# A change to a kernel

A Trainium2 kernel in raw Bass. Each change is traced through the code before it is run; then its result is given, and at the end why.

## The inputs

From the reference program:

~~~python
kernel_name = 'mk_xattn_ffn_d4_seqx_r4_a3c9ac'
~~~

The reference program's inputs, by name, type and shape:

~~~text
x: float32 [1, 2048, 256]
ctx_768: float32 [1, 1601, 192]
mask_BxS2_bf1: bool [1, 1601]
L0_xattn_Wq: float32 [256, 256]
L0_xattn_bq: float32 [256]
L0_xattn_Wkv: float32 [512, 192]
L0_xattn_bkv: float32 [512]
L0_xattn_Wo: float32 [256, 256]
L0_xattn_bo: float32 [256]
L0_ffn_gate_weight: float32 [16, 256]
L0_ffn_expert_up: float32 [16, 256, 128]
L0_ffn_expert_down: float32 [16, 128, 256]
L0_ffn_shared_up: float32 [256, 512]
L0_ffn_shared_down: float32 [512, 256]
L1_xattn_wq: float32 [256, 256]
L1_xattn_bq: float32 [256]
L1_xattn_wk: float32 [192, 256]
L1_xattn_bk: float32 [256]
L1_xattn_wv: float32 [192, 256]
L1_xattn_bv: float32 [256]
L1_xattn_wo: float32 [256, 256]
L1_xattn_bo: float32 [256]
L1_ffn_router_w: float32 [8, 256]
L1_ffn_w1: float32 [8, 1024, 256]
L1_ffn_b1: float32 [8, 1024]
L1_ffn_w2: float32 [8, 256, 1024]
L1_ffn_b2: float32 [8, 256]
L2_xattn_Wq: float32 [256, 256]
L2_xattn_bq: float32 [256]
L2_xattn_Wk: float32 [256, 192]
L2_xattn_bk: float32 [256]
L2_xattn_Wv: float32 [256, 192]
L2_xattn_bv: float32 [256]
L2_xattn_Wo: float32 [256, 256]
L2_xattn_bo: float32 [256]
L2_ffn_Wg: float32 [256, 8]
L2_ffn_bg: float32 [8]
L2_ffn_We: float32 [8, 256, 256]
L2_ffn_be: float32 [8, 256]
L3_xattn_Wq: float32 [256, 256]
L3_xattn_Wk: float32 [192, 256]
L3_xattn_Wv: float32 [192, 256]
L3_xattn_Wo: float32 [256, 256]
L3_ffn_router_w: float32 [256, 16]
L3_ffn_router_b: float32 [16]
L3_ffn_w_gate: float32 [16, 256, 352]
L3_ffn_w_up: float32 [16, 256, 352]
L3_ffn_w_down: float32 [16, 352, 256]
L3_ffn_sw_gate: float32 [256, 352]
L3_ffn_sw_up: float32 [256, 352]
L3_ffn_sw_down: float32 [352, 256]
~~~

## The kernel

This version passes the check below. Parts that the changes do not touch are left out, as marked.

~~~python
import concourse.bass as bass
from concourse import mybir
from contextlib import ExitStack
T, D, S, DC = 2048, 256, 1601, 192
P = 128
NT = T // P
Q = 512
NQ = T // Q
TPQ = Q // P
NK = (S + P - 1) // P
KREM = S - (NK - 1) * P
NG = 4
# ... lines 13 to 31 left out
class Count:
    def __init__(self, sem, n=0):
        self.sem, self.n, self.it, self.per, self.first = sem, n, None, 0, 0
    def loop(self, it, first, per):
        self.it, self.first, self.per, self.start = it, first, per, self.n
# ... lines 37 to 39 left out
    def step(self, more=1):
        self.n += more
    def at(self, back=0):
        v = self.n - back
        assert v > 0, self.sem
        return v if self.it is None or self.per == 0 else (self.it - self.first) * self.per + v
# ... lines 46 to 48 left out
def side_schedule(g, hpg, first, last, queries=False):
# ... lines 50 to 54 left out
    early = [("max", (g + 2) % NG, u, c) for u in range(half) for c in range(4)] if nxt2 else []
    jobs = late + early[:6] + ([("turn", (g + 1) % NG)] if nxt1 else []) + early[6:]
    spread = NK if nxt2 else NK - 3
    cut = chunk_of(len(jobs), spread) + [len(jobs)] * (NK - spread)
    slots = [jobs[cut[k]:cut[k + 1]] for k in range(NK)]
    if g == 0 and not first:
        for i in range(TPQ // 2):
            slots[8 + 2 * i].append(("out", i))
    if g == 0 and first and queries:
# ... lines 64 to 72 left out
def early_jobs(L, hpg):
    at = {0: dict(aggr=20, root=21, norm=22, turn=24, query=26, split=28, first=33, per=2),
          2: dict(aggr=16, root=17, norm=18, turn=20, query=22, split=25, first=30, per=3)}[L]
    jobs, slots = side_prologue(hpg), {}
    for n, job in enumerate(jobs):
        slots.setdefault(at["first"] + n // at["per"], []).append(job)
# ... lines 79 to 85 left out
def projection_order(L, part):
    keys, values = [("key", u) for u in range(8)], [("value", v) for v in range(NK)]
# ... lines 88 to 93 left out
LATE_VALUES = {1: range(4, 7), 2: range(7, 10), 3: range(10, NK)}
# ... lines 95 to 99 left out
        self.last, self.n = [None, None], 0
    def take(self, kind):
        buf, before = self.n % 2, self.last[self.n % 2]
# ... lines 103 to 105 left out
        self.last[buf] = (self.counts[kind].sem, self.counts[kind].n,
                          self.landed[kind][buf].sem, self.landed[kind][buf].n)
        return buf, before
def build(nc, A, out):
# ... lines 110 to 120 left out
    with ctx:
        def sb(name, shape, dt=f32, stack=ctx):
            return stack.enter_context(nc.sbuf_tensor(name, shape, dt))
        def sem(name):
            return ctx.enter_context(nc.semaphore(name))
        X = sb("x_res", [P, NT, D])
# ... lines 127 to 130 left out
        mask_u8 = sb("mask_u8", [P, NK], u8)
        mask_col = sb("mask_col", [P, NK])
# ... lines 133 to 144 left out
        stat = sb("stat", [P, NT, 6])
        mv = sb("mv", [P, NT, 2])
        rstd = sb("rstd", [P, NT])
        shift = sb("shift", [P, NT])
        WQ = sb("wq", [P, 2, D])
        BQ = sb("bq", [P, 2])
        BQS = sb("bq_scaled", [P, 2])
        WK0 = sb("wk0", [P, D])
        WK1 = sb("wk1", [DC - P + 1, D])
        WV0 = sb("wv0", [P, D])
        WV1 = sb("wv1", [DC - P + 1, D])
        WO = sb("wo", [P, NG // 2, D])
        BO = sb("bo", [P, D])
        first = ExitStack()
        with first:
            mask_row_u8 = sb("mask_row_u8", [1, S], u8, first)
        att = ExitStack()
        with att:
            PR = [sb(f"probs{i}", [P, 2, Q], f32, att) for i in range(4)]
            OS = [sb(f"o_sum{i}", [P, Q], f32, att) for i in range(2)]
            RD = sb("recip", [P, 16], f32, att)
            DEN = [sb(f"row_sum{i}", [32, 64], f32, att) for i in range(2)]
            RDX = [sb(f"recip_wide{i}", [P, Q], f32, att) for i in range(2)]
            OT = sb("o_t", [P, NG // 2, Q], f32, att)
            KS = sb("k_stack", [100, 16, S], bf16, att)
            V = sb("v", [P, NK, 512], f32, att)
            QS = [sb(f"q_stack{i}", [100, 4, Q], bf16, att) for i in range(4)]
            MX4 = [sb(f"mx4_{i}", [P, 16, 4], f32, att) for i in range(2)]
            MX = [sb(f"mx{i}", [P, 16], f32, att) for i in range(2)]
            MN = sb("m_neg", [16, P], f32, att)
            MR = sb("m_rest", [16, P], f32, att)
            MP = sb("m_part", [16, 4, P], bf16, att)
            QK = [sb(f"qk{i}", [P, Q], f32, att) for i in range(2)]
            QP = [sb(f"qk_part{i}", [P, 3, Q], bf16, att) for i in range(2)]
            XNC = sb("xn_chunk", [P, TPQ, D], f32, att)
# ... lines 180 to 186 stand in the diff
        tab, rows_tab = ExitStack(), ExitStack()
        small, dense, routing, all_l1 = ExitStack(), ExitStack(), ExitStack(), ExitStack()
        def routing_buffers(tag, stack):
            b = dict(zip("prob sel masked".split(),
                         [sb(f"{n}_{tag}", [P, NT, 16], f32, stack) for n in "prob sel masked".split()]))
            b["turned"] = sb(f"turned_{tag}", [P, 2 * NT * 16], f32, stack)
            b["rank"], b["within"] = (b["turned"][:, i * NT * 16:(i + 1) * NT * 16].rearrange("p (t e) -> p t e", e=16)
                                      for i in range(2))
            if tag == "s":
                b["t4"] = [sb(f"t4_{tag}_{i}", [P, NT, 4], f32, stack) for i in range(6)]
            b["r1"] = sb(f"r1_{tag}", [P, NT], f32, stack)
            b["big"] = [sb(f"big_{tag}_{i}", [P, 16, 16], f32, stack) for i in range(2)]
            return b
        with tab:
            comb = sb("comb", [P, NT, 20], f32, tab)
            first_place = sb("first_place", [P, 16], f32, tab)
            B2 = sb("b2", [8, D], f32, tab)
            count_up = sb("count_up", [P, P], f32, tab)
            with small:
                WUS = [sb(f"w_up_s{i}", [P, 1024], f32, small) for i in range(2)]
                silu_ffn = ExitStack()
                with silu_ffn:
                    HTS = [sb(f"h_t_s{i}", [P, 1, Q], f32, silu_ffn) for i in range(2)]
                combT_small = sb("comb_t_s", [8, T], f32, small)
                routing_small = routing_buffers("s", small)
            rows_tab.__enter__()
            B2B = sb("b2_all", [P, 8 * D], f32, rows_tab)
            NE = sb("expert_tiles", [P, 8], f32, rows_tab)
            EB = sb("expert_begin", [P, 8], f32, rows_tab)
            EE = sb("expert_end", [P, 8], f32, rows_tab)
            TF = sb("tile_expert", [P, TILES], f32, rows_tab)
            TE = sb("tile_expert_i", [P, TILES], i32, rows_tab)
            TM = sb("tile_match", [P, TILES], f32, rows_tab)
# ... lines 220 to 273 left out
        s_xn = sem("s_xn")
# ... lines 275 to 300 left out
        s_pr = sem("s_pr")
# ... lines 302 to 311 left out
        s_sf = sem("s_sf")
# ... lines 313 to 369 left out
        def key_rows(k):
            return P if k < NK - 1 else KREM
# ... lines 372 to 380 left out
        def _(sp):
# ... lines 382 to 500 left out
            sp.dma_start(X[:, 0:TPQ, :], x_chunks[0]).then_inc(s_x0, 16)
# ... lines 502 to 504 left out
            for c in range(1, NQ):
                sp.dma_start(X[:, c * TPQ:(c + 1) * TPQ, :], x_chunks[c]).then_inc(s_in, 16)
# ... lines 507 to 524 left out
            sp.dma_start(mask_u8[:, 0:NK - 1], A["mask"][:, 0:P * (NK - 1)].rearrange("a (k p) -> p (a k)", p=P),
                         allow_slow_non_contiguous=True).then_inc(s_mask, 16)
            sp.dma_start(mask_u8[0:KREM, NK - 1:NK], A["mask"][:, P * (NK - 1):S].rearrange("a p -> p a"),
# ... lines 528 to 545 left out
            for L in range(4):
# ... lines 547 to 562 left out
                pairs = NK * a["hpg"] // 2
                def iteration(it, first, last):
                    for g in range(NG):
                        if not (first and g == 0):
                            pv.step(pairs)
                        if not (last and g > 0):
                            if not (first and g == 0):
                                sp.wait_ge(s_pv, pv.at())
                            if first:
                                wait_landed(qd)
                            load_queries(L, (it, 3) if g == 0 else (it + 1, g - 1), (g + 3) % 4)
                        if not (first and g == 0):
                            os_.step()
                            move_row_sums()
                            spread_reciprocals()
                        if L in AHEAD and first and g == 0:
                            for d in range(1, 3):
                                for m in range(2):
                                    store_query_parts(d, m)
                        if not (last and g == NG - 1):
                            store_max_rows(L, (g + 1) % NG)
                        if L in AHEAD and first and g == 0:
                            for m in range(2):
                                store_query_parts(3, m)
                iteration(0, True, False)
                for it in range(1, NQ - 1):
                    iteration(it, False, False)
                iteration(NQ - 1, False, True)
# ... lines 591 to 602 left out
                def store_normalized():
                    for c in range(NQ):
                        sp.wait_ge(s_xn, (NQ + 1) * L + c + 2)
                        sp.dma_start(x_rows.rearrange("(c t p) d -> c p t d", t=TPQ, p=P)[c],
                                     XN[:, c * TPQ:(c + 1) * TPQ, :]).then_inc(s_px, 16)
# ... lines 608 to 620 left out
                    def at(name):
                        return A[name][bass.ds(e, 1)].rearrange("a p x -> (a p) x")
# ... lines 623 to 659 left out
                elif L == 1:
# ... lines 661 to 685 left out
                else:
# ... lines 687 to 701 left out
                    def store_result(c):
                        sp.wait_ge(s_ix, ix0[L] + 2 * TPQ * (c + 1))
                        sp.dma_start(out.rearrange("(c t p) d -> c p t d", t=TPQ, p=P)[c],
                                     X[:, c * TPQ:(c + 1) * TPQ, :]).then_inc(s_out, 16)
# ... lines 706 to 717 left out
        def _(pool):
# ... lines 719 to 727 left out
            def normalize_chunk(d, into):
                for i in range(TPQ):
                    t = d * TPQ + i
                    last = pool.tensor_scalar(into[:, i, :], X[:, t, :], mv[:, t, 0:1], rstd[:, t:t + 1],
                                              ALU.subtract, ALU.mult)
                last.then_inc(s_xp, 1)
            def link(ins):
                n[0] += 1
                ins.then_inc(s_const, 1)
                pool.wait_ge(s_const, n[0])
            def masks():
                pool.wait_ge(s_mask, 3 * 16)
                link(pool.memset(mask_col[:], 0.0))
                for r, lo, hi in ((P, 0, NK - 1), (KREM, NK - 1, NK)):
                    link(pool.tensor_copy(mask_col[0:r, lo:hi], mask_u8[0:r, lo:hi]))
                    link(pool.tensor_scalar(mask_col[0:r, lo:hi], mask_col[0:r, lo:hi], 1.0, -MASKED,
                                            ALU.subtract, ALU.mult))
                link(pool.tensor_scalar(mask_row, mask_row_u8[:], 1.0, -MASKED, ALU.subtract, ALU.mult))
# ... lines 746 to 749 left out
            def split(qk, qp_, n, done):
                link(pool.tensor_tensor(qk[:, 0:n], qk[:, 0:n], qp_[:, 0, 0:n], ALU.subtract))
                link(pool.tensor_copy(qp_[:, 1, 0:n], qk[:, 0:n]))
                pool.tensor_tensor(qp_[:, 2, 0:n], qk[:, 0:n], qp_[:, 1, 0:n], ALU.subtract).then_inc(done, 1)
# ... lines 754 to 785 left out
            for L in range(4):
# ... lines 787 to 803 left out
                def divide_sums(g):
# ... lines 805 to 807 left out
                    if g % 2 == 0:
                        pool.tensor_tensor(pair, OS[0][:], RDX[0][:], ALU.mult).then_inc(s_ot, 1)
                    else:
                        link(pool.tensor_tensor(OS[1][:], OS[1][:], RDX[1][:], ALU.mult))
                        pool.tensor_tensor(pair, pair, OS[1][:], ALU.add).then_inc(s_ot, 1)
                def split_max_rows():
# ... lines 814 to 819 left out
                    link(pool.tensor_tensor(rest, neg, MP[0:4 * hpg, 1, :], ALU.subtract))
                    link(pool.tensor_copy(MP[0:4 * hpg, 2, :], rest))
                    pool.tensor_tensor(MP[0:4 * hpg, 3, :], rest, MP[0:4 * hpg, 2, :], ALU.subtract).then_inc(s_mp, 1)
# ... lines 823 to 846 left out
                if L < 3:
                    wa.step(16 * 5)
                    pool.wait_ge(s_wa, wa.at())
                    pool.wait_ge(s_xn, NQ * L + L + 1)
                    pool.wait_ge(s_xp, (NQ - 1) * (L + 1))
                    pool.wait_ge(s_const, n[0])
                    for t in range(NT):
                        last = pool.tensor_tensor(X[:, t, :], X[:, t, :], BO[:], ALU.add)
# ... lines 855 to 926 left out
                elif L == 3:
# ... lines 928 to 949 left out
        def _(act):
# ... lines 951 to 966 left out
            def root(lo=0, hi=NT):
                stat_c.step()
                act.wait_ge(s_stat, stat_c.at())
                act.activation(rstd[:, lo:hi], mv[:, lo:hi, 1], ACT.Sqrt).then_inc(s_std, 1)
# ... lines 971 to 1028 left out
            def normalize_ahead():
                act.wait_ge(s_rs, rs.at())
                for d in range(1, NQ):
                    for i in range(TPQ):
                        t = d * TPQ + i
                        last = act.activation(XNQ[d][:, i, :], X[:, t, :], ACT.Identity,
                                              bias=shift[:, t:t + 1], scale=rstd[:, t:t + 1])
                    last.then_inc(s_xp, 1)
            def early_part(at, n):
                if n == at["root"]:
                    root(0, TPQ)
# ... lines 1040 to 1044 left out
            for L in range(4):
# ... lines 1046 to 1050 left out
                if L == 0:
                    root(0, TPQ)
# ... lines 1053 to 1060 left out
                    root(TPQ, NT)
# ... lines 1062 to 1071 left out
                    xt.step()
                    act.wait_ge(s_xt, xt.at())
                    for half in range(2):
                        act.activation(xnT[:, half, d * Q:(d + 1) * Q], PS[:, half, :], ACT.Copy).then_inc(s_xtc, 1)
                    for m in range(2):
                        qj.step()
                        act.wait_ge(s_qj, qj.at())
                        buf = take("query")
                        for dst in (QK[buf][:], QP[buf][:, 0, :]):
                            last = act.activation(dst, PS[:, 2 + m, :], ACT.Identity, bias=BQS[:, m:m + 1], scale=scale)
                        last.then_inc(s_qe, 1)
                    if L == 0:
                        for n in LATE_VALUES[d]:
                            copy_values(0, n)
                pair = [0]
                def exps(k):
                    r = key_rows(k)
                    bias = mask_col if L == 3 else None
                    for j in range(npair):
                        b = pair[0] % 2
                        sc.step()
                        act.wait_ge(s_sc, sc.at())
                        if pv.n > 3:
                            act.wait_ge(s_pv, pv.at(3))
                        pv.step()
                        act.activation(PR[pair[0] % 4][0:r, :, :], PS[0:r, 2 * b:2 * b + 2, :], ACT.Exp,
                                       bias=mask_col[0:r, k:k + 1] if L == 3 else zero_col[0:r, :],
                                       scale=1.0).then_inc(s_pr, 1)
                        pair[0] += 1
                def copy_sums(g):
                    o.step(NK * npair)
                    act.wait_ge(s_pv, o.at())
                    if ot.n > 1:
# ... lines 1105 to 1112 stand in the diff
                                copy_sums((g - 1) % NG)
# ... lines 1114 to 1120 stand in the diff
                rl.step()
                act.wait_ge(s_rl, rl.at())
                act.activation(wide[:, :, dh:pw], RD[:, 0:TPQ * hpg].unsqueeze(2).to_broadcast([P, TPQ * hpg, dh]),
                               ACT.Copy).then_inc(s_rw, 1)
                act.activation(warm[:], zero_col[:], ACT.Sqrt)
                fence(act, fences)
# ... lines 1127 to 1133 stand in the diff
                LT = (routing_small if L in (0, 2) else routing_large)["turned"]
                act.activation(LT[:, 0:Q], PS[:, 5, :], ACT.Copy).then_inc(s_lt, 1)
                lc.step()
                act.wait_ge(s_lc, lc.at())
                act.activation(PB[:, :, 0:E], LG[:, :, 0:E], ACT.Sigmoid if L == 0 else ACT.Exp).then_inc(s_ex, 1)
                if L < 3:
                    copy_projections(L + 1, 0)
                if L == 2:
                    for c in range(NQ):
                        ctc.step()
                        act.wait_ge(s_ct, ctc.at())
                        act.activation(combT_small[:, c * Q:(c + 1) * Q], PS[0:8, c % 2, :], ACT.Copy).then_inc(s_ctc, 1)
                if L == 2:
                    dn.step(4 * NT)
                    at, _ = early_jobs(L, ATT[L + 1]["hpg"])
                    for n in range(4 * NT):
                        early_part(at, n)
                    root(TPQ, NT)
                elif L == 0:
                    at, _ = early_jobs(L, ATT[L + 1]["hpg"])
                    for n in range(len(dense_units(0))):
                        h.step()
                        act.wait_ge(s_h, h.at())
                        if dn.n > TPQ:
                            act.wait_ge(s_y, dn.at(TPQ))
                        dn.step(TPQ)
                        act.activation(HTS[n % 2][:, 0, :], PS[:, n % 2, :], ACT.Silu).then_inc(s_hr, 1)
                        early_part(at, n)
                    hr.step(len(dense_units(0)))
                    root(TPQ, NT)
                elif L == 1:
                    act.wait_ge(s_bt, 1)
                    act.activation(BT[:].rearrange("p i q -> p q i"),
# ... lines 1167 to 1184 left out
                    root(0, TPQ)
# ... lines 1186 to 1189 left out
                    root(TPQ, NT)
                    for n in range(7, NK):
# ... lines 1192 to 1220 left out
                            c.end(8)
                if L == 3:
                    fence(act, fences)
        @block.vector
        def _(dve):
            fences = [0]
            v = Count(s_v)
            std, xn = Count(s_std), Count(s_xn)
            kc, qc, kp, qp = Count(s_kc), Count(s_qc), Count(s_kp), Count(s_qp)
            tab_ready, bq = Count(s_tab), Count(s_bq)
            staged = Staging({"key": Count(s_kp), "query": Count(s_qp)},
                             {"key": [Count(s) for s in s_kd], "query": [Count(s) for s in s_qd]})
            sj, md = Count(s_sj), Count(s_md)
            os_ = Count(s_os)
            lg, ex = Count(s_lg), Count(s_ex)
            gl = Count(s_gl)
            by = Count(s_by)
            h, sg, dn, y, yf = Count(s_h), Count(s_sg), Count(s_y, Y_FREE), Count(s_y, Y_FREE), Count(s_yf, YF_FREE)
            sf, rs_in = Count(s_sf), Count(s_dn)
            yd = [Count(q) for q in s_yd]
            ix, yg = Count(s_ix), [Count(q) for q in s_yg]
            up, tr = Count(s_up), Count(s_tr)
            def link(ins):
                ins.then_inc(s_v, 1)
                v.step()
                dve.wait_ge(s_v, v.at())
            def variances(lo, hi):
                dve.wait_ge(s_v, v.at())
                for t in range(lo, hi):
                    last = dve.bn_aggr(mv[:, t, :], stat[:, t, :])
                link(last)
                dve.tensor_scalar(mv[:, lo:hi, 1], mv[:, lo:hi, 1], EPS, None, ALU.add).then_inc(s_stat, 1)
            def deviations(lo, hi):
# ... lines 1254 to 1262 stand in the diff
                dve.sem_inc(s_rs, 1)
            def normalized(c, into):
                for i in range(TPQ):
                    t = c * TPQ + i
                    last = dve.tensor_scalar(into[i], X[:, t, :], mv[:, t, 0:1], rstd[:, t:t + 1],
                                             ALU.subtract, ALU.mult)
# ... lines 1269 to 1277 stand in the diff
                    last = dve.tensor_tensor(tiles, tiles, XN[:, c * TPQ:(c + 1) * TPQ, :], ALU.add)
                if keep:
                    link(last)
            def normalize_chunk(c):
                normalized(c, [XNC[:, i, :] for i in range(TPQ)])
            def split(qk, parts, n, done):
                link(dve.tensor_tensor(qk[:, 0:n], qk[:, 0:n], parts[:, 0, 0:n], ALU.subtract))
                link(dve.tensor_copy(parts[:, 1, 0:n], qk[:, 0:n]))
                dve.tensor_tensor(parts[:, 2, 0:n], qk[:, 0:n], parts[:, 1, 0:n], ALU.subtract).then_inc(done, 1)
            fence(dve, fences)
            dve.wait_ge(s_x0, 16)
            for t in range(TPQ):
                last = dve.bn_stats(stat[:, t, :], X[:, t, :])
            link(last)
            variances(0, TPQ)
            deviations(0, TPQ)
            normalize_chunk(0)
            for n, kind in enumerate(FIRST_UNITS):
                buf, _ = staged.take(kind)
                if kind == "key":
                    kc.step()
                    dve.wait_ge(s_kc, kc.at())
                    u = FIRST_UNITS[:n].count("key")
                    split(QK[buf], QP[buf], min(Q, S - u * Q), s_kp)
                else:
                    qc.step()
                    dve.wait_ge(s_qc, qc.at())
                    split(QK[buf], QP[buf], Q, s_qp)
            dve.wait_ge(s_in, 3 * 16)
            for t in range(TPQ, NT):
                last = dve.bn_stats(stat[:, t, :], X[:, t, :])
            link(last)
            variances(TPQ, NT)
            deviations(TPQ, NT)
            shifts()
            def attention_jobs(L):
# ... lines 1314 to 1317 left out
                def side(job, it):
# ... lines 1319 to 1322 left out
                    if job[0] == "max":
                        _, g, u, c = job
                        ins = dve.reduce_max(MX4[g % 2][:, u, c:c + 1], PS[:, bank, 0:CK[c]], AX.X)
                        ins.then_inc(s_sf, 1)
                        if u == units - 1 and c == 3:
                            dve.wait_ge(s_sf, sf.at())
                            dve.reduce_max(MX[g % 2][:, 0:units], MX4[g % 2][:, 0:units, :], AX.X).then_inc(s_mx, 1)
                    elif job[0] == "turn":
                        neg, rest = MN[0:units, :], MR[0:units, :]
                        dve.tensor_scalar(neg, PS[0:units, bank, 0:P], -1.0, None, ALU.mult).then_inc(s_sf, 1)
                        dve.wait_ge(s_sf, sf.at())
                        dve.sem_inc(s_mn, 1)
                        if ahead[0]:
# ... lines 1336 to 1338 left out
                            link(dve.tensor_tensor(rest, neg, MP[0:units, 1, :], ALU.subtract))
                            link(dve.tensor_copy(MP[0:units, 2, :], rest))
                            dve.tensor_tensor(MP[0:units, 3, :], rest, MP[0:units, 2, :], ALU.subtract).then_inc(s_mp, 1)
                            md.step(16 * NG * NQ)
                    elif job[0] == "den":
                        odd = job[1] % 2
                        sums = PS[:, bank, :].rearrange("p (a w) -> p a w", w=pw)[:, :, dh - odd]
                        dve.reciprocal(RD[:, 0:nd], sums).then_inc(s_sf, 1)
                        dve.wait_ge(s_sf, sf.at())
                        dve.sem_inc(s_rl, 1)
                    elif job[0] == "spread":
                        pair = OT[:, job[1] // 2, :]
                        dve.wait_ge(s_ot, NG * NQ * (L + 1) - 1)
                        dve.tensor_tensor(OS[1][:], OS[1][:], PS[:, bank, :], ALU.mult).then_inc(s_sf, 1)
                        dve.wait_ge(s_sf, sf.at())
                        dve.tensor_tensor(pair, pair, OS[1][:], ALU.add).then_inc(s_ot, 1)
                    elif job[0] == "xturn":
                        _, d, half = job
                        dve.tensor_copy(xnT[:, half, d * Q:(d + 1) * Q], PS[:, bank, :]).then_inc(s_sf, 1)
                        if half == 1:
                            dve.wait_ge(s_sf, sf.at())
                            dve.sem_inc(s_xt, 1)
                    elif job[0] == "xquery":
# ... lines 1362 to 1364 left out
                        dve.tensor_scalar(QK[buf][:], PS[:, bank, :], scale, BQS[:, m:m + 1],
                                          ALU.mult, ALU.add).then_inc(s_sf, 1)
                        dve.wait_ge(s_sf, sf.at())
                        dve.sem_inc(s_qe, 1)
                    elif job[0] == "last":
                        t = (it - 1) * TPQ + 2 * job[1]
                        x = X[:, t:t + 2, :]
                        dve.tensor_tensor(x, x, PS[:, 2 * job[1]:2 * job[1] + 2, 0:D], ALU.add).then_inc(s_sf, 1)
                    else:
                        t = (it - 1) * TPQ + 2 * job[1]
                        x = X[:, t:t + 2, :].rearrange("p a d -> p (a d)")
                        dve.tensor_tensor(x, x, PS[:, bank, :], ALU.add).then_inc(s_sf, 1)
# ... lines 1377 to 1381 left out
                def sides(jobs, it):
                    for job in jobs:
                        sf.step()
# ... lines 1385 to 1388 left out
                qc.step()
                dve.wait_ge(s_qc, qc.at())
                split(QK[buf], QP[buf], Q, s_qp)
            for L in range(4):
                a = ATT[L]
                dh, pw, hpg, nsub = a["dh"], a["pw"], a["hpg"], a["nsub"]
                if L not in AHEAD:
                    for m in range(6 if L == 2 else 0):
                        staged.take("query")
                    if L == 0:
                        for u in range(4):
                            staged.take("key")
                        for m in range(6):
                            staged.take("query")
                    tab_ready.step(2)
                    dve.wait_ge(s_tab, tab_ready.at())
                    bq.step()
                    dve.wait_ge(s_bq, bq.at())
                    njob, ahead, sides, invert_row_sums = attention_jobs(L)
                    sides(side_prologue(hpg), 0)
                else:
                    njob, ahead, sides, invert_row_sums = early
                ahead[0] = False
                def iteration(it, first, last):
                    njob[0] = 0
                    for g in range(NG):
                        for k, slot in enumerate(side_schedule(g, hpg, first, last, L in AHEAD)):
                            if k == 4 and not (first and g == 0):
                                if L in AHEAD and first and g == 1:
                                    tab_ready.step()
                                    dve.wait_ge(s_tab, tab_ready.at())
                                invert_row_sums((g - 1) % NG)
                            sides(slot, it)
# ... lines 1422 to 1431 stand in the diff
                for it in range(1, NQ - 1):
                    iteration(it, False, False)
                iteration(NQ - 1, False, True)
                njob[0] = 0
                sides([("den", NG - 1), ("spread", NG - 1)] + [("last", i) for i in range(TPQ // 2)], NQ)
                dve.wait_ge(s_sf, sf.at())
                for t in range(NT - TPQ, NT):
                    last = dve.bn_stats(stat[:, t, :], X[:, t, :])
                link(last)
                fence(dve, fences)
                f = FFN[L]
                E, ft, topk = f["E"], f["ft"], f["topk"]
                rt = routing_small if L in (0, 2) else routing_large
                PB, SL, MK, RK, WI = (rt[n] for n in ("prob", "sel", "masked", "rank", "within"))
                if L in (1, 3):
                    SL = SELB
                R1, BIG, T4 = rt["r1"], rt["big"], rt.get("t4")
                normalize_tokens(L == 3)
                for u in range(8 if L < 3 else 0):
                    staged.take("key")
                gl.step({0: 6 * 16, 1: 32, 2: 16, 3: 0}[L])
                tab_ready.step()
                dve.wait_ge(s_tab, tab_ready.at())
                NB = TILES if L == 1 else 16 * CT
                nyt = [0]
                hjob = [0]
                def add_tile(t, e):
                    y.step()
                    dve.wait_ge(s_y, y.at())
                    if yf.n > 3:
                        dve.wait_ge(s_yf, yf.at(3))
                    yf.step()
                    b = 4 + nyt[0] % 4 if L == 3 else 2 + nyt[0] % 3
                    nyt[0] += 1
                    c = comb[:, t, e:e + 1]
                    dve.scalar_tensor_tensor(X[:, t, :], PS[:, b, 0:D], c, X[:, t, :], ALU.mult, ALU.add).then_inc(s_yf, 1)
                def shared_product():
# ... lines 1469 to 1480 left out
                    dve.tensor_tensor(HT[c % 2][0:rows, t, :], SG[p][0:rows, :],
                                      PS[0:rows, 2 * p + 1, :], ALU.mult).then_inc(s_hr, 1)
# ... lines 1483 to 1485 left out
                if L in (1, 3):
                    link(dve.tensor_reduce(COL[:, 0:1], tri_f[:], AX.X, ALU.add))
                    link(dve.tensor_scalar(COL[:, 1:2], COL[:, 0:1], -1.0, float(P), ALU.mult, ALU.add))
                    link(dve.tensor_scalar(COL[:, 0:1], COL[:, 1:2], -1.0, None, ALU.add))
                    dve.tensor_copy(tri[:], tri_f[:])
                    dve.tensor_scalar(THR[:], count_up[:, 0:16 * CT + 1], float(P), None, ALU.mult)
# ... lines 1492 to 1498 left out
                def rank(z, out_, n):
# ... lines 1500 to 1507 left out
                    for d in range(1, n):
# ... lines 1509 to 1514 left out
                        link(dve.tensor_tensor(back[:, :, d:n], back[:, :, d:n], now, ALU.subtract))
# ... lines 1516 to 1526 left out
                if L > 0:
                    link(dve.reduce_max(R1[:], l, AX.X))
                    if L == 1:
                        rank(l, rk, E)
                    dve.tensor_tensor(l, l, wide(R1), ALU.subtract).then_inc(s_lc, 1)
# ... lines 1532 to 1535 left out
                if L == 0:
# ... lines 1537 to 1551 left out
                    for i in range(4):
                        last = dve.tensor_tensor(m4[:, :, :, i], p4[:, :, :, i], T4[0][:], ALU.mult)
                    link(last)
                    rank(mk, rk, E)
                elif L >= 2:
                    link(dve.tensor_reduce(R1[:], pb, AX.X, ALU.add))
                    link(dve.reciprocal(R1[:], R1[:]))
                    link(dve.tensor_tensor(pb, pb, wide(R1), ALU.mult))
# ... lines 1560 to 1565 left out
                link(dve.tensor_tensor(pb, pb, sl, ALU.mult))
                link(dve.tensor_reduce(R1[:], pb, AX.X, ALU.add))
# ... lines 1568 to 1570 left out
                if L == 0:
                    link(dve.tensor_scalar(R1[:], R1[:], 2.5, None, ALU.mult))
                cb = comb[:, :, 0:E]
                if L in (0, 2):
                    dve.tensor_tensor(cb, pb, wide(R1), ALU.mult).then_inc(s_cb, 1)
                else:
                    link(dve.tensor_tensor(cb, pb, wide(R1), ALU.mult))
# ... lines 1578 to 1584 left out
                    if L == 3:
# ... lines 1586 to 1589 left out
                        link(dve.tensor_tensor(cb, cb, wi, ALU.mult))
                        link(dve.tensor_scalar(wi, wi, -1.0, -BEYOND, ALU.add, ALU.mult))
                        link(dve.tensor_tensor(pos, pos, wi, ALU.add))
                    else:
# ... lines 1594 to 1596 left out
                        link(dve.tensor_reduce(NE[:], big, AX.X, ALU.add))
                        big = BIG[0][:, 0:E, 0:E]
                        link(dve.tensor_tensor(big, NE[:].unsqueeze(1).to_broadcast([P, E, E]), less[:, 0:E, 0:E], ALU.mult))
                        link(dve.tensor_reduce(EB[:], big, AX.X, ALU.add))
                        link(dve.tensor_tensor(EE[:], EB[:], NE[:], ALU.add))
                        link(dve.tensor_scalar(EB[:], EB[:], float(P), None, ALU.mult))
                        link(dve.tensor_tensor(pos, counted[:, 0:NT], EB[:].unsqueeze(1).to_broadcast([P, NT, E]), ALU.add))
                    def place(r):
                        link(dve.scalar_tensor_tensor(mt, rk, float(r), pos, ALU.is_equal, ALU.mult))
                        link(dve.tensor_reduce(IP[r][:], mt, AX.X, ALU.add))
                    def weight(r):
                        link(dve.scalar_tensor_tensor(mt, rk, float(r), cb, ALU.is_equal, ALU.mult))
                        link(dve.tensor_reduce(WR[r][:], mt, AX.X, ALU.add))
                    def tile_of_place(r):
                        link(dve.tensor_tensor(GE[:, :, 0:NB + 1], IP[r][:].unsqueeze(2).to_broadcast([P, NT, NB + 1]),
                                               THR[:, 0:NB + 1].unsqueeze(1).to_broadcast([P, NT, NB + 1]), ALU.is_ge))
                        dve.tensor_tensor(HOTT[r][:, :, 2, 0:NB], GE[:, :, 0:NB], GE[:, :, 1:NB + 1], ALU.subtract)
                        link(dve.tensor_reduce(PT[:], GE[:, :, 1:NB + 1], AX.X, ALU.add))
                        link(dve.scalar_tensor_tensor(PW[:], PT[:], -float(P), IP[r][:], ALU.mult, ALU.add))
                    def hot_parts(r):
                        dve.tensor_tensor(HOTT[r][:, :, 0:2, 0:NB],
                                          HOTT[r][:, :, 2:3, 0:NB].to_broadcast([P, NT, 2, NB]),
                                          VALS[:].unsqueeze(3).to_broadcast([P, NT, 2, NB]), ALU.mult)
# ... lines 1620 to 1622 left out
                    def tiles_of_experts():
# ... lines 1624 to 1626 left out
                        link(dve.tensor_reduce(TF[:], tb, AX.X, ALU.add))
# ... lines 1628 to 1630 left out
                    def tokens_of_places():
# ... lines 1632 to 1635 left out
                        link(dve.scalar_tensor_tensor(tok, sums[:, 1], float(P), to, ALU.mult, ALU.add))
                        dve.tensor_scalar(un, tok, 0.0, BEYOND, ALU.is_equal, ALU.mult)
                        link(dve.scalar_tensor_tensor(to, sums[:, 2], float(T), tok, ALU.mult, ALU.add))
# ... lines 1639 to 1677 left out
                if L == 2:
                    for t in range(NT):
                        by.step()
                        dve.wait_ge(s_by, by.at())
                        dve.tensor_tensor(X[:, t, :], X[:, t, :], PS[:, 4 + t % 4, 0:D], ALU.add).then_inc(s_yf, 1)
                        yf.step()
                def fetched(L, lo, hi):
                    for t in range(lo, hi):
                        yg[t % RING].step(16)
                        dve.wait_ge(s_yg[t % RING], yg[t % RING].at())
                        for r in range(2):
# ... lines 1689 to 1691 left out
                            dve.scalar_tensor_tensor(X[:, t, :], YT[t % RING][:, r, :], WR[r][:, t:t + 1], X[:, t, :],
                                                     ALU.mult, ALU.add).then_inc(s_ix, 1)
                        if L == 1:
                            dve.wait_ge(s_ix, ix.at())
                            dve.bn_stats(stat[:, t, :], X[:, t, :]).then_inc(s_v, 1)
                            v.step()
                def add_unit(n):
                    e, c = dense_units(0)[n]
                    for i in range(TPQ):
                        t = c * TPQ + i
                        add_tile(t, 16 + e if e < 4 else e - 4)
                        if e == 19:
                            dve.wait_ge(s_yf, yf.at())
                            dve.bn_stats(stat[:, t, :], X[:, t, :]).then_inc(s_v, 1)
                            v.step()
                def add_pair(n):
# ... lines 1708 to 1710 left out
                    for k in range(2):
                        dve.wait_ge(s_yf, yf.at())
                        yf.step()
                        dve.scalar_tensor_tensor(X[:, t, :], PS[:, n % 4, k * D:(k + 1) * D],
                                                 comb[:, t, i * 2 + k:i * 2 + k + 1], X[:, t, :],
                                                 ALU.mult, ALU.add).then_inc(s_yf, 1)
                    if i == 3:
                        dve.wait_ge(s_yf, yf.at())
                        dve.bn_stats(stat[:, t, :], X[:, t, :]).then_inc(s_v, 1)
                        v.step()
                def early_part(at, n):
                    if n == at["aggr"]:
                        variances(0, TPQ)
                    if n == at["norm"]:
                        deviations(0, TPQ)
# ... lines 1726 to 1733 left out
                if L in (0, 2):
                    early = attention_jobs(L + 1)
                    at, slots = early_jobs(L, ATT[L + 1]["hpg"])
                    units = len(dense_units(L))
                    for n in range(units):
                        if L == 2:
                            add_pair(n)
                        early[2](slots.get(n, []), 0)
# ... lines 1742 to 1748 left out
                    variances(TPQ, NT)
                elif L == 1:
# ... lines 1751 to 1795 left out
                    variances(0, TPQ)
                    fetched(L, 4, 5)
                    deviations(0, TPQ)
# ... lines 1799 to 1804 left out
                    variances(TPQ, NT)
                    deviations(TPQ, NT)
                    shifts()
                else:
# ... lines 1809 to 1817 left out
                    def products(par):
                        for t, rows in enumerate(ft):
# ... lines 1820 to 1825 left out
                            dve.tensor_tensor(HT[par][0:rows, t, 0:CAP], SG[p][0:rows, 0:CAP],
                                              PS[0:rows, 2 * p + 1, 0:CAP], ALU.mult).then_inc(s_hr, 1)
# ... lines 1828 to 1844 left out
        def _(pe):
            fences = [0]
            mm = pe.matmul
            xn, xtc, wa, wk, wq = Count(s_xn), Count(s_xtc), Count(s_wa), Count(s_wk), Count(s_wq)
# ... lines 1849 to 1851 left out
            pr, use, cs, ot, sf, mx = Count(s_pr), Count(s_pr), Count(s_os), Count(s_ot), Count(s_sf), Count(s_mx)
# ... lines 1853 to 1860 left out
            def turn_chunk(bank, tile):
                xn.step()
                pe.wait_ge(s_xn, xn.at())
# ... lines 1864 to 1869 left out
            def turn_tokens():
                for c in range(NQ):
                    if c > 1:
                        pe.wait_ge(s_xtc, xtc.at(2))
                    turn_chunk(2 * (c % 2), lambda i: XN[:, c * TPQ + i, :])
# ... lines 1875 to 1944 left out
            def attention_jobs(L):
# ... lines 1946 to 1952 left out
                def side(job):
# ... lines 1954 to 1961 left out
                    elif job[0] == "turn":
                        mx.step()
                        pe.wait_ge(s_mx, mx.at())
                    elif job[0] == "den":
                        cs.step()
                        pe.wait_ge(s_os, cs.at())
                    elif job[0] == "spread":
                        rw.step()
                        pe.wait_ge(s_rw, rw.at())
                    elif job[0] in ("out", "last") and job[1] == 0:
                        ot.step(NG)
                        pe.wait_ge(s_ot, ot.at())
                    elif job[0] == "xturn" and job[2] == 0:
                        xp.step()
                        pe.wait_ge(s_xp, xp.at())
                    elif job[0] == "xquery":
                        pe.wait_ge(s_sf, turned[job[1]])
                    if njob[0] == 1:
                        if sf.n > 0:
                            pe.wait_ge(s_sf, sf.at(0))
                    elif not fresh:
                        if sf.n > 2:
                            pe.wait_ge(s_sf, sf.at(2))
                    sf.step()
# ... lines 1986 to 1990 left out
                    elif job[0] == "turn":
                        last = pe.transpose(PS[0:units, bank, 0:P], MX[job[1] % 2][:, 0:units], ident[:])
                    elif job[0] == "den":
                        for i in range(TPQ):
                            last = pe.transpose(PS[:, bank, i * P:(i + 1) * P], OS[1][:, i * P:(i + 1) * P], ident[:])
                    elif job[0] == "spread":
                        for i in range(TPQ):
                            last = pe.transpose(PS[:, bank, i * P:(i + 1) * P], RDX[1][:, i * P:(i + 1) * P], ident[:])
                    elif job[0] == "xturn":
# ... lines 2000 to 2002 left out
                        turned[d] = sf.n
                    elif job[0] == "xquery":
                        last = project_query(bank, job[1], job[2])
                    elif job[0] == "last":
# ... lines 2007 to 2030 left out
                def weigh(g, k):
                    r = key_rows(k)
                    for j in range(npair):
                        use.step()
                        pe.wait_ge(s_pr, use.at())
                        for i in range(2):
                            jj = 2 * j + i
                            last = mm(PS[pw * jj:pw * jj + pw, 4, :],
                                      V[0:r, k, (g * hpg + jj) * pw:(g * hpg + jj) * pw + pw],
                                      PR[used[0] % 4][0:r, i, :], start=k == 0, stop=k == NK - 1,
# ... lines 2041 to 2068 left out
            for L in range(4):
# ... lines 2070 to 2088 left out
                else:
                    njob, side, scores, weigh, turn_ahead, query_ahead = early
# ... lines 2091 to 2104 left out
                for n, job in enumerate(jobs):
                    side(job)
                    if n >= lead and n % every == every - 1 and behind:
# ... lines 2108 to 2110 left out
                        elif kind == "value":
                            project_value(0, u, u < 2)
                        elif kind == "turn":
# ... lines 2114 to 2120 left out
                def iteration(first, last):
                    njob[0] = 0
                    for g in range(NG):
                        if not (last and g > 0):
                            ql[(g + 3) % 4].step(7 * 16)
                        mr.step(16)
                        pe.wait_ge(s_mr, mr.at())
                        for k, slot in enumerate(side_schedule(g, hpg, first, last, L in AHEAD)):
                            for job in slot[:2]:
                                side(job)
                            cut = [2 + n for n in chunk_of(max(len(slot) - 2, 0), 2 * npair)]
                            for j in range(npair):
                                for i in range(2):
                                    scores(g, k, j, i)
                                    for job in slot[cut[2 * j + i]:cut[2 * j + i + 1]]:
                                        side(job)
                            if k == 0 and not (first and g == 0):
                                weigh((g - 1) % NG, NK - 1)
                            elif k > 0:
                                if k == 1 and not (first and g == 0):
                                    cs.step()
                                    pe.wait_ge(s_os, cs.at())
                                weigh(g, k - 1)
                iteration(True, False)
                for it in range(1, NQ - 1):
                    iteration(False, False)
                iteration(False, True)
                weigh(NG - 1, NK - 1)
# ... lines 2149 to 2289 left out
                if L in (0, 2):
                    early = attention_jobs(L + 1)
# ... lines 2292 to 2294 left out
                    for n in range(len(dense_units(L))):
# ... lines 2296 to 2303 left out
                        if n == at["first"]:
                            begin_maxima(L + 1)
                        for job in slots.get(n, []):
                            early[1](job)
# ... lines 2308 to 2311 left out
                elif L == 1:
# ... lines 2313 to 2509 left out
~~~

## The check

Each version is built for the chip and then run in the instruction-level simulator with its race detector on. The run must end, and the outputs must be finite and agree with the reference within bounds. A version can fail by a data race, a semaphore race, a deadlock, NaN or inf, wrong values, a read of memory that it has not written, or a refusal by the build. The simulator fills memory that was never written with NaN and refuses most reads of bytes that still belong to an earlier tile.

## Change 1, to the kernel above

~~~diff
--- before.py
+++ after.py
@@ -180,7 +180,7 @@
             XNQ = [XNC[:]] + [PR[d][:].rearrange("p a (b n) -> p (a b) n", n=D) for d in range(1, NQ)]
         ln2 = ExitStack()
         with ln2:
-            sb("skip_sums", [P, 4 * 2 * Q + 2 * Q + 2 * 64 + 16 + 2 * Q + NG // 2 * Q + Q], f32, ln2)
+            sb("skip_sums", [P, 4 * 2 * Q + 2 * Q + 2 * 64 + 16 + 2 * Q + NG // 2 * Q], f32, ln2)
             sb("skip_keys", [100, 16, S], bf16, ln2)
             sb("skip_values", [P, NK, 512], f32, ln2)
             XN = sb("xn", [P, NT, D], f32, ln2)
@@ -1105,8 +1105,10 @@
                         act.wait_ge(s_ot, ot.at(1))
                     ot.step()
                     act.activation(OS[g % 2][:], PS[:, 4, :], ACT.Copy).then_inc(s_os, 1)
-                def iteration(first):
+                def iteration(first, last=False):
                     for g in range(NG):
+                        if last and g == NG - 1:
+                            root(0, NT - TPQ)
                         for k in range(NK):
                             exps(k)
                             if k == 0 and not (first and g == 0):
@@ -1114,7 +1116,7 @@
                 iteration(True)
                 for it in range(1, NQ - 1):
                     iteration(False)
-                iteration(False)
+                iteration(False, True)
                 copy_sums(NG - 1)
                 wide = RDX[1][:].rearrange("p (a w) -> p a w", w=pw)
                 act.activation(wide[:, :, 0:dh], zero_col[:].unsqueeze(2).to_broadcast([P, TPQ * hpg, dh]), ACT.Copy)
@@ -1127,7 +1129,7 @@
                 f = FFN[L]
                 E, ft = f["E"], f["ft"]
                 PB = (routing_small if L in (0, 2) else routing_large)["prob"]
-                root()
+                root(NT - TPQ, NT)
                 copy_turned(range(NQ), 0)
                 lr.step()
                 act.wait_ge(s_lr, lr.at())
@@ -1254,9 +1256,26 @@
                 std.step()
                 dve.wait_ge(s_std, std.at())
                 link(dve.reciprocal(rstd[:, lo:hi], rstd[:, lo:hi]))
-            def statistics():
-                variances(0, NT)
-                deviations(0, NT)
+            def normalize_early(g, k):
+                early = NT - TPQ
+                if g == NG - 2:
+                    if k == 0:
+                        dve.wait_ge(s_sf, sf.at())
+                    if k < early:
+                        last = dve.bn_stats(stat[:, k, :], X[:, k, :])
+                        if k == early - 1:
+                            link(last)
+                    else:
+                        variances(0, early)
+                elif k == 1:
+                    deviations(0, early)
+                elif k >= NK - early // 2:
+                    for t in range(early - 2 * (NK - k), early - 2 * (NK - k) + 2):
+                        last = dve.tensor_scalar(XN[:, t, :], X[:, t, :], mv[:, t, 0:1], rstd[:, t:t + 1],
+                                                 ALU.subtract, ALU.mult)
+                    if t % TPQ == TPQ - 1:
+                        last.then_inc(s_xn, 1)
+                        xn.step()
             def shifts():
                 link(dve.scalar_tensor_tensor(shift[:, TPQ:NT], mv[:, TPQ:NT, 0], -1.0, rstd[:, TPQ:NT],
                                               ALU.mult, ALU.mult))
@@ -1269,9 +1288,9 @@
                 last.then_inc(s_xn, 1)
                 xn.step()
             def normalize_tokens(keep):
-                statistics()
-                for c in range(NQ):
-                    normalized(c, [XN[:, c * TPQ + i, :] for i in range(TPQ)])
+                variances(NT - TPQ, NT)
+                deviations(NT - TPQ, NT)
+                normalized(NQ - 1, [XN[:, t, :] for t in range(NT - TPQ, NT)])
                 for c in range(NQ if keep else 0):
                     dve.wait_ge(s_xn, xn.at(NQ - 1 - c))
                     tiles = X[:, c * TPQ:(c + 1) * TPQ, :]
@@ -1422,10 +1441,8 @@
                             if L in AHEAD and first and g == 0 and k == 0:
                                 deviations(TPQ, NT)
                                 dve.sem_inc(s_rs, 1)
-                            if last and g == NG - 1 and k < NT - TPQ:
-                                if k == 0:
-                                    dve.wait_ge(s_sf, sf.at())
-                                dve.bn_stats(stat[:, k, :], X[:, k, :])
+                            if last and g >= NG - 2:
+                                normalize_early(g, k)
                 iteration(0, True, False)
                 if L < 3:
                     dve.wait_ge(s_bo, L + 1)
~~~

### Trace

1. Hunks in order.
- `skip_sums` loses `Q` floats (2048 bytes per partition), so `XN` starts 2048 bytes lower over the `att` buffers.
- The scalar-engine `iteration` gains `last` and calls `root(0, NT - TPQ)` before group 3 of the last iteration.
- The last `iteration` call passes `True`.
- `root()` becomes `root(NT - TPQ, NT)`.
- `statistics` is replaced by `normalize_early(g, k)`. It touches `stat`, `mv`, `rstd`, `X`, `XN`, `s_sf`, `s_v`, `s_stat`, `s_std`, `s_xn`.
- `normalize_tokens` keeps only the last chunk.
- The vector loop calls `normalize_early` for g = 2 and 3 of the last iteration.

2. Place of `XN`. Before `KS` the `att` stack holds `PR` 4·2·512 = 4096 floats, `OS` 1024, `RD` 16, `DEN` 128, `RDX` 1024 and `OT` 1024, in all 7312 floats or 29248 bytes. The new `skip_sums` is 4096+1024+128+16+1024+1024 = 7312 floats. `skip_keys` and `skip_values` have the shapes of `KS` and `V`. All sizes are multiples of 32 bytes (51232 = 32·1601), so `XN` starts exactly at `QS[0]`. One `QS` buffer is 4·512·2 = 4096 bytes and one chunk of `XN` is 4·256·4 = 4096 bytes. Chunk c therefore lies exactly on `QS[c]`. With the old offset, chunk 2 would have reached into `QS[3]`.

3. Loop trips. NK = 13 and `early` = 12. At g = 2, k = 0..11 gives `bn_stats` of tiles 0..11, k = 11 links, and k = 12 runs `variances(0, 12)`. At g = 3, k = 1 runs `deviations(0, 12)`. From k >= 13 - 6 = 7 two tiles go out: k = 7 tiles 0,1; k = 8 tiles 2,3 with an increment; k = 10 tiles 6,7 with an increment; k = 12 tiles 10,11 with an increment. Tiles 12..15 follow in `normalize_tokens`. Every tile is written once.

4. Are tiles 0..11 of `X` final at g = 2 of iteration 3? The `out` jobs sit in slots 8 and 10 of g = 0 and add chunk `it - 1` = 2, tiles 8..11. At g = 2, k = 0 `dve.wait_ge(s_sf, sf.at())` waits for all of them. The bias addition by the pool precedes this through `dve.wait_ge(s_bo, L + 1)` after iteration 0 for L < 3. The remaining `last` jobs touch tiles 12..15. The old code read the same tiles one group later, and no printed job writes them in between.

5. Does writing chunks 0..2 race with reads of `QS[0..2]`? `load_queries(..., (g + 3) % 4)` with `(it + 1, g - 1)` puts group g's queries in `QS[g]`. In the last iteration only g = 0 loads, into `QS[3]`, since the guard is `not (last and g > 0)`. Scores of group 3 should thus read `QS[3]`, which chunk 3 covers only after `fence(dve, fences)`. The body of `scores` is left out; the printed index rule is what supports this.
The last reads of `QS[2]` are the scores of g = 2. PE then issues `weigh(2, 12)` after the scores of (3, 0). `copy_sums(2)` waits on `s_pv` and increments `s_os`; its result passes through `move_row_sums` to `invert_row_sums(2)`, called by the vector engine at g = 3, k = 4. Its wait lines are left out, but it consumes that copy's sums. The Trainium skill's tensor-engine page states that matmuls complete in program order, so this chain covers the score reads. The first `XN` write is at k = 7, after it.

6. Could `root(0, 12)` on the scalar engine deadlock? It waits for `s_stat` from `variances` at g = 2, k = 12, with all exps of g = 2 already issued. Besides the row sums of g = 1 that it awaits at k = 4, copied in g = 2, the vector engine needs only side jobs through slot 12 of g = 2. PE issues those around scores (2, 12), whose banks are freed by exps of g = 2. `exps` itself waits `pv.at(3)`, a lag behind scores that PE has already reached. None needs an exp of g = 3. The vector engine then meets `deviations` at g = 3, k = 1, after the scalar engine has been released. No cycle closes.

7. Counts. Each layer now has two roots and two `variances` for this normalization, in the same order: (0,12), then (12,16). `stat_c.step()` pairs with `s_stat` and `std.step()` with `s_std`. `s_xn` still rises by 3 + 1 = 4 per layer here, plus one for the next attention chunk. `(NQ + 1) * L + c + 2` gives 2, 3, 4, 5 at L = 0, after the initial 1. The pool's `NQ * L + L + 1` is unchanged. In `normalize_tokens(True)`, `xn.at(3)` down to `xn.at(0)` still name chunks 0 to 3.

8. Same-engine hazards. `bn_stats` at k = 11 is linked before `bn_aggr`; earlier ones precede it on a strict FIFO engine, as the Trainium skill's vector-engine discussion and queue notes support. `variances` links before adding EPS, and that sum reaches Sqrt by `s_stat`. The reciprocal is linked before tiles are normalized. The vector engine's reads of `mv` when it normalizes tiles follow its `s_std` wait, which the scalar engine signals only after seeing `s_stat`.

9. Are earlier readers of `mv` and `rstd` finished? Pool work of `normalize_chunk` is covered by its `s_xp` wait before the bias addition, and so by `s_bo`. For L = 3 the reader is the pool's `normalize_chunk`, consumed through `s_xp` and the `xturn` jobs long before iteration 3. Sqrt on (0,12) leaves `rstd` of tiles 12..15 for the second root.

10. Does the lower `XN` meet a new neighbour? Next-layer query loads already overlapped half of `QS[0]` and all of the others, so they had to follow the `XN` reads. Large FFN buffers that share this area are declared in omitted lines 220 to 273. Whether one ends inside the newly covered 2048 bytes cannot be formed from the print. The peak shrinks or stays, so space is no concern. Operands are ordinary SBUF vector and scalar ones.

11. The riskiest new access is the write of `XN` chunks 0..2 before the fence, over live query buffers. The exact overlay and the row-sum chain at k = 4 close it; the unseen FFN layout is the remaining doubt. The forecast is a pass.

Verdict before the run: it passes the check (chance of passing: 80 in 100).

### Result

The version passed the check.

## Why change 1 passed

A near version failed with a data race:

~~~text
RaceCondition: Single-core race (core 0)
WRITE(xn) without proper synchronization with prior op READ(q_stack3) which is PE instruction #2727, but this WRITE is only synchronized with PE instructions through #2718.
Prior Instruction I-25433 :  PE Matmult wait:S[s_pr]>=393 out=[dt.float32@ps_set:[[4096, 128], [1, 512]]] in=[dt.bfloat16@q_stack3_set:[[2048, 100], [1, 512]], dt.bfloat16@k_stack_set+19468:[[25616, 100], [1, 128]]] start_tensor_calc=True stop_tensor_calc=True tile_size=(128, 128) tile_position=(0, 0) 
[cut]
~~~

From that version to this one:

~~~diff
--- before.py
+++ after.py
@@ -181,5 +181,5 @@
         ln2 = ExitStack()
         with ln2:
-            sb("skip_sums", [P, 4 * 2 * Q + 2 * Q + 2 * 64 + 16 + 2 * Q + NG // 2 * Q + Q], f32, ln2)
+            sb("skip_sums", [P, 4 * 2 * Q + 2 * Q + 2 * 64 + 16 + 2 * Q + NG // 2 * Q], f32, ln2)
             sb("skip_keys", [100, 16, S], bf16, ln2)
             sb("skip_values", [P, NK, 512], f32, ln2)
~~~

The riskiest place is the write of `XN` tiles 0 to 11 while group 3 is still scoring. After its row-sum work at k = 4, no later vector wait in group 3 is printed that tracks the score matmuls, so the layout must keep these writes off `QS[3]`.

The new `skip_sums` is 7312 floats, exactly `PR`, `OS`, `RD`, `DEN`, `RDX` and `OT`. `XN` then starts at `QS[0]`, and its 4096-byte chunks match the `QS` buffers. Tiles 0 to 11 cover `QS[0..2]`. Chunk 3, on `QS[3]`, is written after `fence(dve, fences)`.

The near version keeps `+ Q`, 2048 bytes more. Chunk 2 then covers bytes 10240 to 14336 from `QS[0]`, and `QS[3]` starts at 12288. Tiles 10 and 11 fall on it. The message names `WRITE(xn)` against `READ(q_stack3)` by a PE matmul. Its key offset is 19468 = 12·1601 + 256, which fits unit 12, k = 2, and `s_pr` 393 = 15·26 + 3 fits group 3 of the last iteration with 26 pairs a group (likely layer 0).

For `QS[0..2]`, the `s_pv` to `s_os` chain follows group 2's matmuls. The deciding rule, that aliased bytes need order with earlier reads, comes from the message. Matmuls completing in program order comes from the tensor-engine page.

The trace in hindsight. Steps 2 and 5 decided it: the exact overlay, and the row-sum chain after group 2. Step 2 also foresaw the near version's failure, that chunk 2 "would have reached into `QS[3]`". Step 5 rested partly on left-out lines, the body of `scores` and the waits of `invert_row_sums`; the message's `q_stack3` read in group 3 supports its index rule. Step 10 left the FFN layout in omitted lines open; the pass settles that for the simulator only, and a chip run is not run.

To carry over. When writes to a buffer that aliases live ones are moved ahead of a fence, add up the byte offset of each chunk against each live buffer, and find for each overlapped buffer the wait that follows its last read.
